# A change to a kernel

A Trainium2 kernel in Tile for eight cores. Each change is traced through the code before it is run; then its result is given, and at the end why.

## The kernel

This version passes the check below.

~~~python
import math
from contextlib import ExitStack
from concourse import mybir
FP32 = mybir.dt.float32
BF16 = mybir.dt.bfloat16
ALU = mybir.AluOpType
ACT = mybir.ActivationFunctionType
AX = mybir.AxisListType
E = 8
H = 16
CHUNKS = ((0, 1), (1, 2), (2, 4), (4, 6), (6, 8))
def input_shard_spec():
    return {"L0_attn_x": (("core_a", "core_b", "hbm"), None, None)}
def kernel(tc, ins, outs):
    nc = tc.nc
    out = outs[0]
    x_in = ins["L0_attn_x"]
    es = ExitStack()
    with es:
        const = es.enter_context(tc.sbuf_pool(name="const", bufs=1))
        work = es.enter_context(tc.sbuf_pool(name="work", bufs=1))
        hpool = es.enter_context(tc.sbuf_pool(name="hp", bufs=6))
        psA = es.enter_context(tc.psum_pool(name="psA", bufs=4))
        psB = es.enter_context(tc.psum_pool(name="psB", bufs=3))
        psC = es.enter_context(tc.psum_pool(name="psC", bufs=1))
        def A(name, shape=(128, 512), dt=FP32):
            return psA.tile(list(shape), dt, name=name, tag="A")
        def B(name, shape=(128, 128), dt=FP32):
            return psB.tile(list(shape), dt, name=name, tag="B")
        x0 = const.tile([128, 2, 128], BF16, name="x0")
        W1 = const.tile([128, E, 512], BF16, name="W1")
        Wl = const.tile([128, E, 512], BF16, name="Wl")
        W2 = const.tile([128, E, 4, 128], BF16, name="W2")
        wg = const.tile([128, E], BF16, name="wg")
        bgb = const.tile([128, E], BF16, name="bgb")
        b2r = const.tile([E, 128], BF16, name="b2r")
        wqkvo = const.tile([128, 4, 128], BF16, name="wqkvo")
        brow = const.tile([5, 128], BF16, name="brow")
        nwb = const.tile([128, 128], BF16, name="nwb")
        def row(nm):
            return ins[nm][:].rearrange("(o e) -> o e", o=1)
        w1d, w2d = ins["L0_ffn_W1"], ins["L0_ffn_W2"]
        nc.sync.dma_start(out=x0[:], in_=x_in[0].rearrange("(t p) d -> p t d", p=128))
        nc.scalar.dma_start(out=W1[127:128, :, :], in_=ins["L0_ffn_b1"][:, :].unsqueeze(0))
        nc.scalar.dma_start(out=wg[:], in_=ins["L0_ffn_w_gate"][:, :])
        for a, b in CHUNKS:
            nc.sync.dma_start(out=W1[0:127, a:b, :], in_=w1d[a:b, 0:127, :].rearrange("e d m -> d e m"))
            nc.scalar.dma_start(out=Wl[0:127, a:b, :], in_=w1d[a:b, 127, :].unsqueeze(0).to_broadcast([127, b - a, 512]))
            nc.sync.dma_start(out=W2[:, a:b], in_=w2d[a:b].rearrange("e (p t) d -> p e t d", t=4))
        for j, nm in enumerate(("Wq", "Wk", "Wv", "Wo")):
            nc.sync.dma_start(out=wqkvo[:, j, :], in_=ins["L0_attn_" + nm][:, :])
        identf = const.tile([128, 128], FP32, name="identf")
        nc.gpsimd.memset(identf[:], 0.0)
        nc.gpsimd.affine_select(out=identf[:], in_=identf[:], compare_op=ALU.not_equal, fill=1.0, base=0,
                                pattern=[[-1, 128]], channel_multiplier=1)
        mhalf = const.tile([128, 1], FP32, name="mhalf")
        nc.vector.memset(mhalf[:], -0.5)
        xTs = {}
        for k in ("a0", "a1", "b0", "b1"):
            xTs[k] = const.tile([128, 128], BF16, name="xT" + k)
            nc.vector.memset(xTs[k][:], 1.0)
        ident = const.tile([128, 128], BF16, name="ident")
        nc.vector.tensor_copy(ident[:], identf[:])
        wg32 = const.tile([128, E], FP32, name="wg32")
        nc.vector.tensor_copy(wg32[:], wg[:])
        nc.gpsimd.dma_start(out=bgb[:], in_=row("L0_ffn_b_gate").to_broadcast([128, E]))
        def rsqrt(var, eps, nm):
            v = work.tile([128, 1], FP32, name="v" + nm)
            r = work.tile([128, 1], FP32, name="r" + nm)
            nc.vector.tensor_scalar(v[:], var, eps[0], eps[1], ALU.mult, ALU.add)
            nc.gpsimd.tensor_tensor(r[:], v[:], mhalf[:], ALU.pow)
            return r
        def layer_stats(x, eps, nm):
            st = work.tile([128, 6], FP32, name="st" + nm)
            mv = work.tile([128, 2], FP32, name="mv" + nm)
            nc.vector.bn_stats(out=st[:], in_=x)
            nc.vector.bn_aggr(out=mv[:], in_=st[:])
            return mv, rsqrt(mv[:, 1:2], eps, nm)
        late = {}
        def ffn(x, dst, f, t):
            nm = "%s%d" % (f, t)
            mv, rs = layer_stats(x, (1.0, 1e-5), nm)
            xn = work.tile([128, 128], FP32, name="xn" + nm)
            nc.vector.tensor_scalar(xn[:], x, mv[:, 0:1], rs[:], ALU.subtract, ALU.mult)
            pt = B("pt" + nm)
            nc.tensor.transpose(pt[:], xn[:], identf[:])
            xT = xTs[nm]
            nc.vector.tensor_copy(xT[0:127, :], pt[0:127, :])
            xT32 = work.tile([128, 128], FP32, name="xT32" + nm)
            nc.scalar.copy(xT32[:], pt[:])
            yield
            hs = {}
            acc = work.tile([128, 128], FP32, name="acc" + nm)
            def up(e):
                ph = A("ph%d" % e + nm, (128, 4, 128))
                for mt in range(4):
                    nc.tensor.matmul(ph[:, mt, :], W1[:, e, mt::4], xT[:], start=True, stop=True)
                hs[e] = hpool.tile([128, 4, 128], BF16, name="h%d" % e + nm, tag="h%d" % t)
                nc.scalar.activation(hs[e][:], ph[:], ACT.Relu)
            up(0)
            yield
            pg = B("pg" + nm, (128, E))
            nc.tensor.matmul(pg[:], xT32[:], wg32[:], start=True, stop=True)
            lg = work.tile([128, E], FP32, name="lg" + nm)
            nc.vector.tensor_tensor(lg[:], pg[:], bgb[:], ALU.add)
            mx = work.tile([128, 8], FP32, name="mx" + nm)
            ix = work.tile([128, 8], mybir.dt.uint32, name="ix" + nm)
            nc.vector.max(mx[:], lg[:])
            nmx = work.tile([128, 1], FP32, name="nmx" + nm)
            nc.vector.tensor_scalar(nmx[:], mx[:, 0:1], -1.0, math.log(2.0), ALU.mult, ALU.add)
            se = work.tile([128, 1], FP32, name="se" + nm)
            ex = work.tile([128, E], FP32, name="ex" + nm)
            nc.scalar.activation(ex[:], lg[:], ACT.Exp, bias=nmx[:], accum_out=se[:])
            nc.vector.max_index(ix[:], mx[:], lg[:])
            ixf = work.tile([128, 1], FP32, name="ixf" + nm)
            nc.vector.tensor_copy(ixf[:], ix[:, 0:1])
            hp = work.tile([128, 1], FP32, name="hp" + nm)
            nc.vector.reciprocal(hp[:], se[:])
            w = work.tile([128, E], FP32, name="w" + nm)
            nc.vector.tensor_scalar(w[:], iota8[:], ixf[:], hp[:], ALU.is_equal, ALU.mult)
            up(1)
            yield
            def down(e):
                py = B("py%d" % e + nm)
                for mt in range(4):
                    nc.tensor.matmul(py[:], hs[e][:, mt, :], W2[:, e, mt, :], start=(mt == 0), stop=(mt == 3))
                o = dst if e == E - 1 else acc[:]
                nc.vector.scalar_tensor_tensor(o, py[:], w[:, e:e + 1], x if e == 0 else acc[:], ALU.mult, ALU.add)
            for s in range(2, E + 2):
                if s < E:
                    up(s)
                down(s - 2)
                if s == 4:
                    wb = work.tile([128, E], BF16, name="wb" + nm)
                    nc.vector.tensor_copy(wb[:], w[:])
                    pw = B("pw" + nm, (E, 128), BF16)
                    nc.tensor.transpose(pw[:], wb[:], ident[:])
                    wT = work.tile([E, 128], BF16, name="wT" + nm)
                    nc.vector.tensor_copy(wT[:], pw[:])
                    pc = B("pc" + nm)
                    nc.tensor.matmul(pc[:], wT[:], b2r[:], start=True, stop=True)
                    nc.vector.tensor_tensor(acc[:], pc[:], acc[:], ALU.add)
                yield
        iota8 = const.tile([128, E], FP32, name="iota8")
        x1 = [const.tile([128, 128], FP32, name="x1%d" % t) for t in range(2)]
        x2 = [const.tile([128, 128], FP32, name="x2%d" % t) for t in range(2)]
        mine = [const.tile([128, 128], BF16, name="mine%d" % t) for t in range(2)]
        f0 = ffn(x0[:, 0, :], x1[0][:], "a", 0)
        f1 = ffn(x0[:, 1, :], x1[1][:], "a", 1)
        next(f0)
        next(f1)
        nc.gpsimd.iota(iota8[:], pattern=[[1, E]], base=0, channel_multiplier=0, allow_small_or_imprecise_dtypes=True)
        nc.gpsimd.dma_start(out=b2r[:], in_=ins["L0_ffn_b2"][:, :])
        for j, nm in enumerate(("attn_bq", "attn_bk", "attn_bv", "attn_bo", "attn_norm_w")):
            nc.gpsimd.dma_start(out=brow[j:j + 1, :], in_=row("L0_" + nm))
        nc.gpsimd.dma_start(out=nwb[:], in_=row("L0_attn_norm_w").to_broadcast([128, 128]))
        keep = const.tile([128, 128], BF16, name="keep")
        nc.gpsimd.memset(keep[:], 1.0)
        nc.gpsimd.affine_select(out=keep[:], in_=keep[:], compare_op=ALU.is_ge, fill=0.0, base=0,
                                pattern=[[1, 128]], channel_multiplier=-1)
        va = [const.tile([128, H, 9], BF16, name="va%d" % t) for t in range(2)]
        for t in range(2):
            nc.gpsimd.memset(va[t][:], 1.0)
        fix = iter(CHUNKS)
        def shift():
            c = next(fix, None)
            if c is not None:
                a, b = c
                nc.vector.tensor_tensor(W1[0:127, a:b, :], W1[0:127, a:b, :], Wl[0:127, a:b, :], ALU.subtract)
        shift()
        next(f0)
        shift()
        next(f0)
        next(f1)
        shift()
        next(f0)
        next(f1)
        shift()
        next(f0)
        next(f1)
        shift()
        for _ in range(2):
            next(f0)
            next(f1)
        pw = A("pwT", (128, 4, 128), BF16)
        for j in range(4):
            nc.tensor.transpose(pw[:, j, :], wqkvo[:, j, :], ident[:])
        pbr = B("pbr", (128, 6), BF16)
        nc.tensor.transpose(pbr[:, 0:5], brow[:], ident[0:5, 0:5])
        bcol = const.tile([128, 6], FP32, name="bcol")
        nc.vector.tensor_copy(bcol[:, 0:5], pbr[:, 0:5])
        bcolb = const.tile([128, 6], BF16, name="bcolb")
        nc.vector.tensor_copy(bcolb[:, 0:5], pbr[:, 0:5])
        WT = const.tile([128, 4, 128], BF16, name="WT")
        nc.vector.tensor_scalar(WT[:, 0:3, :], pw[:, 0:3, :], bcol[:, 4:5], None, ALU.mult)
        nc.vector.tensor_copy(WT[:, 3, :], pw[:, 3, :])
        pbo = B("pbo")
        nc.tensor.matmul(pbo[:], bcolb[:, 2:3].to_broadcast([128, 128]), WT[:, 3, :], start=True, stop=False)
        nc.tensor.matmul(pbo[:], bcolb[:, 3:4].to_broadcast([128, 128]), ident[:], start=False, stop=True)
        bob = const.tile([128, 128], FP32, name="bob")
        nc.vector.tensor_copy(bob[:], pbo[:])
        jm = const.tile([128, 4], FP32, name="jm")
        nc.vector.tensor_reduce(jm[:], ident[:].rearrange("p (i j d) -> p j i d", i=4, j=4), AX.XY, ALU.add)
        jmb = const.tile([128, 4, 128], BF16, name="jmb")
        nc.gpsimd.tensor_copy(jmb[:], jm[:].unsqueeze(2).to_broadcast([128, 4, 128]))
        kT = [const.tile([128, 128], BF16, name="kT%d" % t) for t in range(2)]
        qT = [const.tile([128, 128], BF16, name="qT%d" % t) for t in range(2)]
        qz = [const.tile([128, 4, 128], BF16, name="qz%d" % t) for t in range(2)]
        res = [const.tile([128, 128], FP32, name="res%d" % t) for t in range(2)]
        def qkv(t):
            mv, rs = layer_stats(x1[t][:], (1.0 + 1e-6, 1e-11), "m%d" % t)
            xc = work.tile([128, 128], BF16, name="xc%d" % t)
            nc.vector.tensor_scalar(xc[:], x1[t][:], mv[:, 0:1], rs[:], ALU.subtract, ALU.mult)
            pt = B("ptm%d" % t, dt=BF16)
            nc.tensor.transpose(pt[:], xc[:], ident[:])
            xcT = work.tile([128, 128], BF16, name="xcT%d" % t)
            nc.vector.tensor_copy(xcT[:], pt[:])
            pk = B("pk%d" % t, (128, 2, 128))
            nc.tensor.matmul(pk[:, 0, :], WT[:, 0, :], xcT[:], start=True, stop=True)
            nc.tensor.matmul(pk[:, 1, :], WT[:, 1, :], xcT[:], start=True, stop=True)
            pv = B("pv%d" % t)
            nc.tensor.matmul(pv[:], xcT[:], WT[:, 2, :], start=True, stop=True)
            nc.vector.tensor_scalar(qT[t][:], pk[:, 0, :], bcol[:, 0:1], 8.0 ** -0.5, ALU.add, ALU.mult)
            nc.vector.tensor_tensor(qz[t][:], qT[t][:].unsqueeze(1).to_broadcast([128, 4, 128]), jmb[:], ALU.mult)
            nc.scalar.activation(kT[t][:], pk[:, 1, :], ACT.Identity, bias=bcol[:, 1:2])
            nc.scalar.copy(va[t][:, :, 0:8], pv[:].rearrange("p (h d) -> p h d", d=8))
            xa = work.tile([128, 128], FP32, name="xa%d" % t)
            nc.gpsimd.tensor_scalar(xa[:], x1[t][:], mv[:, 0:1], rs[:], ALU.subtract, ALU.mult)
            nc.gpsimd.tensor_tensor(xa[:], xa[:], nwb[:], ALU.mult)
            nc.gpsimd.tensor_tensor(xa[:], xa[:], bob[:], ALU.add)
            nc.gpsimd.tensor_tensor(res[t][:], xa[:], x1[t][:], ALU.add)
        po = {}
        def scores(t, i):
            r = slice(32 * i, 32 * i + 32)
            Ps = []
            for kt in range(t + 1):
                s = A("s%d%d%d" % (t, i, kt), (128, 4, 128))
                nc.tensor.matmul(s[:], kT[kt][r, :], qz[t][r, :, :], start=True, stop=True)
                P = hpool.tile([128, 4, 128], BF16, name="P%d%d%d" % (t, i, kt), tag="P")
                nc.scalar.activation(P[:], s[:], ACT.Exp)
                if kt == t:
                    nc.vector.tensor_tensor(P[:], P[:], keep[:].unsqueeze(1).to_broadcast([128, 4, 128]), ALU.mult)
                Ps.append(P)
            return Ps
        def values(t, i, Ps):
            for j in range(4):
                h = 4 * i + j
                for kt in range(t + 1):
                    nc.tensor.matmul(po[t][:, h, :], Ps[kt][:, j, :], va[kt][:, h, :], start=(kt == 0), stop=(kt == t))
        def post(t):
            rec = work.tile([128, H], FP32, name="rec%d" % t)
            nc.vector.reciprocal(rec[:], po[t][:, :, 8])
            ob = work.tile([128, H, 8], BF16, name="ob%d" % t)
            nc.vector.tensor_tensor(ob[:], po[t][:, :, 0:8], rec[:].unsqueeze(2).to_broadcast([128, H, 8]), ALU.mult)
            pt = B("pto%d" % t, dt=BF16)
            nc.tensor.transpose(pt[:], ob[:].rearrange("p h d -> p (h d)"), ident[:])
            oT = work.tile([128, 128], BF16, name="oT%d" % t)
            nc.vector.tensor_copy(oT[:], pt[:])
            pp = B("pp%d" % t)
            nc.tensor.matmul(pp[:], oT[:], WT[:, 3, :], start=True, stop=True)
            nc.vector.tensor_tensor(x2[t][:], pp[:], res[t][:], ALU.add)
        def attend(t):
            po[t] = psC.tile([128, H, 9], FP32, name="po%d" % t, tag="C")
            prev = None
            for i in range(4):
                Ps = scores(t, i)
                if prev is not None:
                    values(t, i - 1, prev)
                prev = Ps
            values(t, 3, prev)
        for _ in f0:
            next(f1, None)
        qkv(0)
        for _ in f1:
            pass
        attend(0)
        qkv(1)
        post(0)
        attend(1)
        g0 = ffn(x2[0][:], mine[0][:], "b", 0)
        g1 = ffn(x2[1][:], mine[1][:], "b", 1)
        next(g0)
        next(g0)
        next(g0)
        post(1)
        next(g0)
        next(g1)
        for _ in g0:
            pass
        def gather(t):
            every = const.tile([128, 8, 128], BF16, name="every%d" % t)
            with tc.collective(replica_groups=[list(range(8))], shared_outs=[every[:]], sems=1) as cc:
                (recv,) = cc.sems
                cc.remote_dma_broadcast_einops(every[:], mine[t][:], remote_sem=recv, repeat="R p f -> S p R f")
                cc.wait_inc(recv, 16, acquire=[every[:]])
            nc.sync.dma_start(out=out[:, 128 * t:128 * t + 128, :].rearrange("r p d -> p r d"), in_=every[:])
        for _ in g1:
            pass
        gather(0)
        gather(1)
~~~

## The check

Each version is built for the chip and then run in the instruction-level simulator with its race detector on. The run must end, and the outputs must be finite and agree with the reference within bounds. A version can fail by a data race, a semaphore race, a deadlock, NaN or inf, wrong values, a read of memory that it has not written, or a refusal by the build. The simulator fills memory that was never written with NaN and refuses most reads of bytes that still belong to an earlier tile. Tile gives a tile its slot at its first write; tiles of one tag take their slots in the order in which the code first writes them, while other ready work may be reordered; a deadlock over slots is found when the kernel is built. The race detector takes semaphore waits and drains, with what follows from them, as order. Queue order serves between TensorE's matmuls and transposes, except in the row-tile case below; on another engine it does not order a compute instruction's write after an earlier compute instruction's read, whatever the distance. It also counts as data races, when nothing orders them, two engines on one PSUM bank and 32-partition quadrant, reads included; two matmuls from different row tiles of one tiling mode into one bank and quadrant; and two Pool instructions in which different Q7 cores both read or both write the same 16 partitions, the cores being counted from each operand's start partition. A wait on an engine's compute instruction covers its earlier compute instructions. Most reads of SBUF or PSUM bytes last written under another tensor's name are refused, padding included.

## Change 1, to the kernel above

~~~diff
--- before.py
+++ after.py
@@ -7,8 +7,9 @@
 ACT = mybir.ActivationFunctionType
 AX = mybir.AxisListType
 E = 8
+WARM = 8
 H = 16
-CHUNKS = ((0, 1), (1, 2), (2, 4), (4, 6), (6, 8))
+NB = 4
 def input_shard_spec():
     return {"L0_attn_x": (("core_a", "core_b", "hbm"), None, None)}
 def kernel(tc, ins, outs):
@@ -27,266 +28,303 @@
             return psA.tile(list(shape), dt, name=name, tag="A")
         def B(name, shape=(128, 128), dt=FP32):
             return psB.tile(list(shape), dt, name=name, tag="B")
-        x0 = const.tile([128, 2, 128], BF16, name="x0")
-        W1 = const.tile([128, E, 512], BF16, name="W1")
-        Wl = const.tile([128, E, 512], BF16, name="Wl")
-        W2 = const.tile([128, E, 4, 128], BF16, name="W2")
-        wg = const.tile([128, E], BF16, name="wg")
-        bgb = const.tile([128, E], BF16, name="bgb")
-        b2r = const.tile([E, 128], BF16, name="b2r")
-        wqkvo = const.tile([128, 4, 128], BF16, name="wqkvo")
-        brow = const.tile([5, 128], BF16, name="brow")
-        nwb = const.tile([128, 128], BF16, name="nwb")
-        def row(nm):
-            return ins[nm][:].rearrange("(o e) -> o e", o=1)
-        w1d, w2d = ins["L0_ffn_W1"], ins["L0_ffn_W2"]
-        nc.sync.dma_start(out=x0[:], in_=x_in[0].rearrange("(t p) d -> p t d", p=128))
-        nc.scalar.dma_start(out=W1[127:128, :, :], in_=ins["L0_ffn_b1"][:, :].unsqueeze(0))
-        nc.scalar.dma_start(out=wg[:], in_=ins["L0_ffn_w_gate"][:, :])
-        for a, b in CHUNKS:
-            nc.sync.dma_start(out=W1[0:127, a:b, :], in_=w1d[a:b, 0:127, :].rearrange("e d m -> d e m"))
-            nc.scalar.dma_start(out=Wl[0:127, a:b, :], in_=w1d[a:b, 127, :].unsqueeze(0).to_broadcast([127, b - a, 512]))
-            nc.sync.dma_start(out=W2[:, a:b], in_=w2d[a:b].rearrange("e (p t) d -> p e t d", t=4))
-        for j, nm in enumerate(("Wq", "Wk", "Wv", "Wo")):
-            nc.sync.dma_start(out=wqkvo[:, j, :], in_=ins["L0_attn_" + nm][:, :])
-        identf = const.tile([128, 128], FP32, name="identf")
-        nc.gpsimd.memset(identf[:], 0.0)
-        nc.gpsimd.affine_select(out=identf[:], in_=identf[:], compare_op=ALU.not_equal, fill=1.0, base=0,
-                                pattern=[[-1, 128]], channel_multiplier=1)
-        mhalf = const.tile([128, 1], FP32, name="mhalf")
-        nc.vector.memset(mhalf[:], -0.5)
-        xTs = {}
-        for k in ("a0", "a1", "b0", "b1"):
-            xTs[k] = const.tile([128, 128], BF16, name="xT" + k)
-            nc.vector.memset(xTs[k][:], 1.0)
-        ident = const.tile([128, 128], BF16, name="ident")
-        nc.vector.tensor_copy(ident[:], identf[:])
-        wg32 = const.tile([128, E], FP32, name="wg32")
-        nc.vector.tensor_copy(wg32[:], wg[:])
-        nc.gpsimd.dma_start(out=bgb[:], in_=row("L0_ffn_b_gate").to_broadcast([128, E]))
-        def rsqrt(var, eps, nm):
-            v = work.tile([128, 1], FP32, name="v" + nm)
-            r = work.tile([128, 1], FP32, name="r" + nm)
-            nc.vector.tensor_scalar(v[:], var, eps[0], eps[1], ALU.mult, ALU.add)
-            nc.gpsimd.tensor_tensor(r[:], v[:], mhalf[:], ALU.pow)
-            return r
-        def layer_stats(x, eps, nm):
-            st = work.tile([128, 6], FP32, name="st" + nm)
-            mv = work.tile([128, 2], FP32, name="mv" + nm)
-            nc.vector.bn_stats(out=st[:], in_=x)
-            nc.vector.bn_aggr(out=mv[:], in_=st[:])
-            return mv, rsqrt(mv[:, 1:2], eps, nm)
-        late = {}
-        def ffn(x, dst, f, t):
-            nm = "%s%d" % (f, t)
-            mv, rs = layer_stats(x, (1.0, 1e-5), nm)
-            xn = work.tile([128, 128], FP32, name="xn" + nm)
-            nc.vector.tensor_scalar(xn[:], x, mv[:, 0:1], rs[:], ALU.subtract, ALU.mult)
-            pt = B("pt" + nm)
-            nc.tensor.transpose(pt[:], xn[:], identf[:])
-            xT = xTs[nm]
-            nc.vector.tensor_copy(xT[0:127, :], pt[0:127, :])
-            xT32 = work.tile([128, 128], FP32, name="xT32" + nm)
-            nc.scalar.copy(xT32[:], pt[:])
-            yield
-            hs = {}
-            acc = work.tile([128, 128], FP32, name="acc" + nm)
-            def up(e):
-                ph = A("ph%d" % e + nm, (128, 4, 128))
-                for mt in range(4):
-                    nc.tensor.matmul(ph[:, mt, :], W1[:, e, mt::4], xT[:], start=True, stop=True)
-                hs[e] = hpool.tile([128, 4, 128], BF16, name="h%d" % e + nm, tag="h%d" % t)
-                nc.scalar.activation(hs[e][:], ph[:], ACT.Relu)
-            up(0)
-            yield
-            pg = B("pg" + nm, (128, E))
-            nc.tensor.matmul(pg[:], xT32[:], wg32[:], start=True, stop=True)
-            lg = work.tile([128, E], FP32, name="lg" + nm)
-            nc.vector.tensor_tensor(lg[:], pg[:], bgb[:], ALU.add)
-            mx = work.tile([128, 8], FP32, name="mx" + nm)
-            ix = work.tile([128, 8], mybir.dt.uint32, name="ix" + nm)
-            nc.vector.max(mx[:], lg[:])
-            nmx = work.tile([128, 1], FP32, name="nmx" + nm)
-            nc.vector.tensor_scalar(nmx[:], mx[:, 0:1], -1.0, math.log(2.0), ALU.mult, ALU.add)
-            se = work.tile([128, 1], FP32, name="se" + nm)
-            ex = work.tile([128, E], FP32, name="ex" + nm)
-            nc.scalar.activation(ex[:], lg[:], ACT.Exp, bias=nmx[:], accum_out=se[:])
-            nc.vector.max_index(ix[:], mx[:], lg[:])
-            ixf = work.tile([128, 1], FP32, name="ixf" + nm)
-            nc.vector.tensor_copy(ixf[:], ix[:, 0:1])
-            hp = work.tile([128, 1], FP32, name="hp" + nm)
-            nc.vector.reciprocal(hp[:], se[:])
-            w = work.tile([128, E], FP32, name="w" + nm)
-            nc.vector.tensor_scalar(w[:], iota8[:], ixf[:], hp[:], ALU.is_equal, ALU.mult)
-            up(1)
-            yield
-            def down(e):
-                py = B("py%d" % e + nm)
-                for mt in range(4):
-                    nc.tensor.matmul(py[:], hs[e][:, mt, :], W2[:, e, mt, :], start=(mt == 0), stop=(mt == 3))
-                o = dst if e == E - 1 else acc[:]
-                nc.vector.scalar_tensor_tensor(o, py[:], w[:, e:e + 1], x if e == 0 else acc[:], ALU.mult, ALU.add)
-            for s in range(2, E + 2):
-                if s < E:
-                    up(s)
-                down(s - 2)
-                if s == 4:
-                    wb = work.tile([128, E], BF16, name="wb" + nm)
-                    nc.vector.tensor_copy(wb[:], w[:])
-                    pw = B("pw" + nm, (E, 128), BF16)
-                    nc.tensor.transpose(pw[:], wb[:], ident[:])
-                    wT = work.tile([E, 128], BF16, name="wT" + nm)
-                    nc.vector.tensor_copy(wT[:], pw[:])
-                    pc = B("pc" + nm)
-                    nc.tensor.matmul(pc[:], wT[:], b2r[:], start=True, stop=True)
-                    nc.vector.tensor_tensor(acc[:], pc[:], acc[:], ALU.add)
-                yield
-        iota8 = const.tile([128, E], FP32, name="iota8")
-        x1 = [const.tile([128, 128], FP32, name="x1%d" % t) for t in range(2)]
-        x2 = [const.tile([128, 128], FP32, name="x2%d" % t) for t in range(2)]
-        mine = [const.tile([128, 128], BF16, name="mine%d" % t) for t in range(2)]
-        f0 = ffn(x0[:, 0, :], x1[0][:], "a", 0)
-        f1 = ffn(x0[:, 1, :], x1[1][:], "a", 1)
-        next(f0)
-        next(f1)
-        nc.gpsimd.iota(iota8[:], pattern=[[1, E]], base=0, channel_multiplier=0, allow_small_or_imprecise_dtypes=True)
-        nc.gpsimd.dma_start(out=b2r[:], in_=ins["L0_ffn_b2"][:, :])
-        for j, nm in enumerate(("attn_bq", "attn_bk", "attn_bv", "attn_bo", "attn_norm_w")):
-            nc.gpsimd.dma_start(out=brow[j:j + 1, :], in_=row("L0_" + nm))
-        nc.gpsimd.dma_start(out=nwb[:], in_=row("L0_attn_norm_w").to_broadcast([128, 128]))
-        keep = const.tile([128, 128], BF16, name="keep")
-        nc.gpsimd.memset(keep[:], 1.0)
-        nc.gpsimd.affine_select(out=keep[:], in_=keep[:], compare_op=ALU.is_ge, fill=0.0, base=0,
-                                pattern=[[1, 128]], channel_multiplier=-1)
-        va = [const.tile([128, H, 9], BF16, name="va%d" % t) for t in range(2)]
-        for t in range(2):
-            nc.gpsimd.memset(va[t][:], 1.0)
-        fix = iter(CHUNKS)
-        def shift():
-            c = next(fix, None)
-            if c is not None:
-                a, b = c
-                nc.vector.tensor_tensor(W1[0:127, a:b, :], W1[0:127, a:b, :], Wl[0:127, a:b, :], ALU.subtract)
-        shift()
-        next(f0)
-        shift()
-        next(f0)
-        next(f1)
-        shift()
-        next(f0)
-        next(f1)
-        shift()
-        next(f0)
-        next(f1)
-        shift()
-        for _ in range(2):
-            next(f0)
-            next(f1)
-        pw = A("pwT", (128, 4, 128), BF16)
-        for j in range(4):
-            nc.tensor.transpose(pw[:, j, :], wqkvo[:, j, :], ident[:])
-        pbr = B("pbr", (128, 6), BF16)
-        nc.tensor.transpose(pbr[:, 0:5], brow[:], ident[0:5, 0:5])
-        bcol = const.tile([128, 6], FP32, name="bcol")
-        nc.vector.tensor_copy(bcol[:, 0:5], pbr[:, 0:5])
-        bcolb = const.tile([128, 6], BF16, name="bcolb")
-        nc.vector.tensor_copy(bcolb[:, 0:5], pbr[:, 0:5])
-        WT = const.tile([128, 4, 128], BF16, name="WT")
-        nc.vector.tensor_scalar(WT[:, 0:3, :], pw[:, 0:3, :], bcol[:, 4:5], None, ALU.mult)
-        nc.vector.tensor_copy(WT[:, 3, :], pw[:, 3, :])
-        pbo = B("pbo")
-        nc.tensor.matmul(pbo[:], bcolb[:, 2:3].to_broadcast([128, 128]), WT[:, 3, :], start=True, stop=False)
-        nc.tensor.matmul(pbo[:], bcolb[:, 3:4].to_broadcast([128, 128]), ident[:], start=False, stop=True)
-        bob = const.tile([128, 128], FP32, name="bob")
-        nc.vector.tensor_copy(bob[:], pbo[:])
-        jm = const.tile([128, 4], FP32, name="jm")
-        nc.vector.tensor_reduce(jm[:], ident[:].rearrange("p (i j d) -> p j i d", i=4, j=4), AX.XY, ALU.add)
-        jmb = const.tile([128, 4, 128], BF16, name="jmb")
-        nc.gpsimd.tensor_copy(jmb[:], jm[:].unsqueeze(2).to_broadcast([128, 4, 128]))
-        kT = [const.tile([128, 128], BF16, name="kT%d" % t) for t in range(2)]
-        qT = [const.tile([128, 128], BF16, name="qT%d" % t) for t in range(2)]
-        qz = [const.tile([128, 4, 128], BF16, name="qz%d" % t) for t in range(2)]
-        res = [const.tile([128, 128], FP32, name="res%d" % t) for t in range(2)]
-        def qkv(t):
-            mv, rs = layer_stats(x1[t][:], (1.0 + 1e-6, 1e-11), "m%d" % t)
-            xc = work.tile([128, 128], BF16, name="xc%d" % t)
-            nc.vector.tensor_scalar(xc[:], x1[t][:], mv[:, 0:1], rs[:], ALU.subtract, ALU.mult)
-            pt = B("ptm%d" % t, dt=BF16)
-            nc.tensor.transpose(pt[:], xc[:], ident[:])
-            xcT = work.tile([128, 128], BF16, name="xcT%d" % t)
-            nc.vector.tensor_copy(xcT[:], pt[:])
-            pk = B("pk%d" % t, (128, 2, 128))
-            nc.tensor.matmul(pk[:, 0, :], WT[:, 0, :], xcT[:], start=True, stop=True)
-            nc.tensor.matmul(pk[:, 1, :], WT[:, 1, :], xcT[:], start=True, stop=True)
-            pv = B("pv%d" % t)
-            nc.tensor.matmul(pv[:], xcT[:], WT[:, 2, :], start=True, stop=True)
-            nc.vector.tensor_scalar(qT[t][:], pk[:, 0, :], bcol[:, 0:1], 8.0 ** -0.5, ALU.add, ALU.mult)
-            nc.vector.tensor_tensor(qz[t][:], qT[t][:].unsqueeze(1).to_broadcast([128, 4, 128]), jmb[:], ALU.mult)
-            nc.scalar.activation(kT[t][:], pk[:, 1, :], ACT.Identity, bias=bcol[:, 1:2])
-            nc.scalar.copy(va[t][:, :, 0:8], pv[:].rearrange("p (h d) -> p h d", d=8))
-            xa = work.tile([128, 128], FP32, name="xa%d" % t)
-            nc.gpsimd.tensor_scalar(xa[:], x1[t][:], mv[:, 0:1], rs[:], ALU.subtract, ALU.mult)
-            nc.gpsimd.tensor_tensor(xa[:], xa[:], nwb[:], ALU.mult)
-            nc.gpsimd.tensor_tensor(xa[:], xa[:], bob[:], ALU.add)
-            nc.gpsimd.tensor_tensor(res[t][:], xa[:], x1[t][:], ALU.add)
-        po = {}
-        def scores(t, i):
-            r = slice(32 * i, 32 * i + 32)
-            Ps = []
-            for kt in range(t + 1):
-                s = A("s%d%d%d" % (t, i, kt), (128, 4, 128))
-                nc.tensor.matmul(s[:], kT[kt][r, :], qz[t][r, :, :], start=True, stop=True)
-                P = hpool.tile([128, 4, 128], BF16, name="P%d%d%d" % (t, i, kt), tag="P")
-                nc.scalar.activation(P[:], s[:], ACT.Exp)
-                if kt == t:
-                    nc.vector.tensor_tensor(P[:], P[:], keep[:].unsqueeze(1).to_broadcast([128, 4, 128]), ALU.mult)
-                Ps.append(P)
-            return Ps
-        def values(t, i, Ps):
+        with tc.manual_schedule():
+            x0 = const.tile([128, 2, 128], BF16, name="x0")
+            W1 = const.tile([128, E, 512], BF16, name="W1")
+            wl = const.tile([1, NB, 512], BF16, name="wl")
+            Wl = const.tile([128, E - NB, 512], BF16, name="Wl")
+            W2 = const.tile([128, E, 4, 128], BF16, name="W2")
+            wg = const.tile([128, E], BF16, name="wg")
+            bgb = const.tile([128, E], BF16, name="bgb")
+            b2r = const.tile([E, 128], BF16, name="b2r")
+            wqkvo = const.tile([128, 4, 128], BF16, name="wqkvo")
+            brow = const.tile([5, 128], BF16, name="brow")
+            nwb = const.tile([128, 128], BF16, name="nwb")
+            def row(nm):
+                return ins[nm][:].rearrange("(o e) -> o e", o=1)
+            w1d, w2d = ins["L0_ffn_W1"], ins["L0_ffn_W2"]
+            def load1(a, b):
+                nc.sync.dma_start(out=W1[0:127, a:b, :], in_=w1d[a:b, 0:127, :].rearrange("e d m -> d e m"))
+            def load2(a, b):
+                nc.sync.dma_start(out=W2[:, a:b], in_=w2d[a:b].rearrange("e (p t) d -> p e t d", t=4))
+            nc.sync.dma_start(out=x0[:], in_=x_in[0].rearrange("(t p) d -> p t d", p=128))
+            nc.sync.dma_start(out=wl[:], in_=w1d[0:NB, 127, :].unsqueeze(0))
+            load1(0, 2)
+            nc.sync.dma_start(out=wg[:], in_=ins["L0_ffn_w_gate"][:, :])
+            nc.sync.dma_start(out=W1[127:128, :, :], in_=ins["L0_ffn_b1"][:, :].unsqueeze(0))
+            nc.sync.dma_start(out=bgb[:], in_=row("L0_ffn_b_gate").to_broadcast([128, E]))
+            load2(0, 2)
+            load1(2, 4)
+            load2(2, 4)
+            load1(4, 6)
+            nc.sync.dma_start(out=Wl[0:127], in_=w1d[NB:E, 127, :].unsqueeze(0).to_broadcast([127, E - NB, 512]))
+            load2(4, 6)
+            load1(6, 8)
+            load2(6, 8)
+            for j, nm in enumerate(("Wq", "Wk", "Wv", "Wo")):
+                nc.sync.dma_start(out=wqkvo[:, j, :], in_=ins["L0_attn_" + nm][:, :])
+            zero = const.tile([128, 512], BF16, name="zero")
+            nc.vector.memset(zero[:], 0.0)
+            mhalf = const.tile([128, 1], FP32, name="mhalf")
+            nc.vector.memset(mhalf[:], -0.5)
+            warm = work.tile([128, 1], FP32, name="warm")
+            nc.scalar.activation(warm[:], mhalf[:], ACT.Exp)
+            ones = const.tile([1, 128], BF16, name="ones")
+            nc.vector.memset(ones[:], 1.0)
+            xTs = {}
+            for k in ("a0", "a1", "b0", "b1"):
+                xTs[k] = const.tile([128, 128], BF16, name="xT" + k)
+                nc.vector.memset(xTs[k][:], 1.0)
+            identf = const.tile([128, 128], FP32, name="identf")
+            nc.gpsimd.memset(identf[:], 0.0)
+            nc.gpsimd.affine_select(out=identf[:], in_=identf[:], compare_op=ALU.not_equal, fill=1.0, base=0,
+                                    pattern=[[-1, 128]], channel_multiplier=1)
+            iota8 = const.tile([128, E], FP32, name="iota8")
+            nc.gpsimd.iota(iota8[:], pattern=[[1, E]], base=0, channel_multiplier=0, allow_small_or_imprecise_dtypes=True)
+            ident = const.tile([128, 128], BF16, name="ident")
+            wg32 = const.tile([128, E], FP32, name="wg32")
+            pz = A("pz")
+            for _ in range(WARM):
+                nc.tensor.matmul(pz[:], zero[:, 0:128], zero[:], start=True, stop=True)
+            def rsqrt(var, eps, nm):
+                v = work.tile([128, 1], FP32, name="v" + nm)
+                r = work.tile([128, 1], FP32, name="r" + nm)
+                nc.vector.tensor_scalar(v[:], var, eps[0], eps[1], ALU.mult, ALU.add)
+                nc.gpsimd.tensor_tensor(r[:], v[:], mhalf[:], ALU.pow)
+                return r
+            def layer_stats(x, eps, nm):
+                st = work.tile([128, 6], FP32, name="st" + nm)
+                mv = work.tile([128, 2], FP32, name="mv" + nm)
+                nc.vector.bn_stats(out=st[:], in_=x)
+                nc.vector.bn_aggr(out=mv[:], in_=st[:])
+                return mv, rsqrt(mv[:, 1:2], eps, nm)
+            def ffn(x, dst, f, t):
+                nm = "%s%d" % (f, t)
+                mv, rs = layer_stats(x, (1.0, 1e-5), nm)
+                yield
+                xn = work.tile([128, 128], FP32, name="xn" + nm)
+                nc.vector.tensor_scalar(xn[:], x, mv[:, 0:1], rs[:], ALU.subtract, ALU.mult)
+                pt = B("pt" + nm)
+                nc.tensor.transpose(pt[:], xn[:], identf[:])
+                yield
+                xT = xTs[nm]
+                nc.vector.tensor_copy(xT[0:127, :], pt[0:127, :])
+                xT32 = work.tile([128, 128], FP32, name="xT32" + nm)
+                nc.scalar.copy(xT32[:], pt[:])
+                yield
+                hs = {}
+                acc = work.tile([128, 128], FP32, name="acc" + nm)
+                def up(e):
+                    ph = A("ph%d" % e + nm, (128, 4, 128))
+                    for mt in range(4):
+                        nc.tensor.matmul(ph[:, mt, :], W1[:, e, mt::4], xT[:], start=True, stop=True)
+                    hs[e] = hpool.tile([128, 4, 128], BF16, name="h%d" % e + nm, tag="h%d" % t)
+                    nc.scalar.activation(hs[e][:], ph[:], ACT.Relu)
+                up(0)
+                yield
+                pg = B("pg" + nm, (128, E))
+                nc.tensor.matmul(pg[:], xT32[:], wg32[:], start=True, stop=True)
+                lg = work.tile([128, E], FP32, name="lg" + nm)
+                nc.vector.tensor_tensor(lg[:], pg[:], bgb[:], ALU.add)
+                mx = work.tile([128, 8], FP32, name="mx" + nm)
+                ix = work.tile([128, 8], mybir.dt.uint32, name="ix" + nm)
+                nc.vector.max(mx[:], lg[:])
+                nmx = work.tile([128, 1], FP32, name="nmx" + nm)
+                nc.vector.tensor_scalar(nmx[:], mx[:, 0:1], -1.0, math.log(2.0), ALU.mult, ALU.add)
+                se = work.tile([128, 1], FP32, name="se" + nm)
+                ex = work.tile([128, E], FP32, name="ex" + nm)
+                nc.scalar.activation(ex[:], lg[:], ACT.Exp, bias=nmx[:], accum_out=se[:])
+                up(1)
+                yield
+                nc.vector.max_index(ix[:], mx[:], lg[:])
+                ixf = work.tile([128, 1], FP32, name="ixf" + nm)
+                nc.vector.tensor_copy(ixf[:], ix[:, 0:1])
+                hp = work.tile([128, 1], FP32, name="hp" + nm)
+                nc.vector.reciprocal(hp[:], se[:])
+                w = work.tile([128, E], FP32, name="w" + nm)
+                nc.vector.tensor_scalar(w[:], iota8[:], ixf[:], hp[:], ALU.is_equal, ALU.mult)
+                def down(e):
+                    py = B("py%d" % e + nm)
+                    for mt in range(4):
+                        nc.tensor.matmul(py[:], hs[e][:, mt, :], W2[:, e, mt, :], start=(mt == 0), stop=(mt == 3))
+                    o = dst if e == E - 1 else acc[:]
+                    nc.vector.scalar_tensor_tensor(o, py[:], w[:, e:e + 1], x if e == 0 else acc[:], ALU.mult, ALU.add)
+                for s in range(2, E + 2):
+                    if s < E:
+                        up(s)
+                    down(s - 2)
+                    if s == 4:
+                        wb = work.tile([128, E], BF16, name="wb" + nm)
+                        nc.vector.tensor_copy(wb[:], w[:])
+                        pw = B("pw" + nm, (E, 128), BF16)
+                        nc.tensor.transpose(pw[:], wb[:], ident[:])
+                        wT = work.tile([E, 128], BF16, name="wT" + nm)
+                        nc.vector.tensor_copy(wT[:], pw[:])
+                        pc = B("pc" + nm)
+                        nc.tensor.matmul(pc[:], wT[:], b2r[:], start=True, stop=True)
+                        nc.vector.tensor_tensor(acc[:], pc[:], acc[:], ALU.add)
+                    yield
+            def shift(e):
+                if e < NB:
+                    pl = A("pl%d" % e)
+                    nc.tensor.matmul(pl[:], ones[:], wl[:, e, :], start=True, stop=True)
+                    nc.vector.tensor_tensor(W1[0:127, e, :], W1[0:127, e, :], pl[0:127, :], ALU.subtract)
+                else:
+                    nc.vector.tensor_tensor(W1[0:127, e, :], W1[0:127, e, :], Wl[0:127, e - NB, :], ALU.subtract)
+            x1 = [const.tile([128, 128], FP32, name="x1%d" % t) for t in range(2)]
+            x2 = [const.tile([128, 128], FP32, name="x2%d" % t) for t in range(2)]
+            mine = [const.tile([128, 128], BF16, name="mine%d" % t) for t in range(2)]
+            f0 = ffn(x0[:, 0, :], x1[0][:], "a", 0)
+            f1 = ffn(x0[:, 1, :], x1[1][:], "a", 1)
+            def run(*gens):
+                for g in gens:
+                    next(g, None)
+            nc.vector.tensor_copy(ident[:], identf[:])
+            run(f0, f1)
+            nc.gpsimd.dma_start(out=b2r[:], in_=ins["L0_ffn_b2"][:, :])
+            for j, nm in enumerate(("attn_bq", "attn_bk", "attn_bv", "attn_bo", "attn_norm_w")):
+                nc.gpsimd.dma_start(out=brow[j:j + 1, :], in_=row("L0_" + nm))
+            nc.gpsimd.dma_start(out=nwb[:], in_=row("L0_attn_norm_w").to_broadcast([128, 128]))
+            keep = const.tile([128, 128], BF16, name="keep")
+            nc.gpsimd.memset(keep[:], 1.0)
+            nc.gpsimd.affine_select(out=keep[:], in_=keep[:], compare_op=ALU.is_ge, fill=0.0, base=0,
+                                    pattern=[[1, 128]], channel_multiplier=-1)
+            va = [const.tile([128, H, 9], BF16, name="va%d" % t) for t in range(2)]
+            for t in range(2):
+                nc.gpsimd.memset(va[t][:], 1.0)
+            nc.vector.tensor_copy(wg32[:], wg[:])
+            shift(0)
+            run(f0, f1)
+            shift(1)
+            run(f0, f1)
+            run(f0)
+            run(f1)
+            shift(2)
+            run(f0)
+            run(f1)
+            shift(3)
+            run(f0, f1)
+            shift(4)
+            run(f0, f1)
+            shift(5)
+            run(f0, f1)
+            shift(6)
+            run(f0, f1)
+            shift(7)
+            run(f0, f1)
+            pw = A("pwT", (128, 4, 128), BF16)
             for j in range(4):
-                h = 4 * i + j
+                nc.tensor.transpose(pw[:, j, :], wqkvo[:, j, :], ident[:])
+            pbr = B("pbr", (128, 6), BF16)
+            nc.tensor.transpose(pbr[:, 0:5], brow[:], ident[0:5, 0:5])
+            bcol = const.tile([128, 6], FP32, name="bcol")
+            nc.vector.tensor_copy(bcol[:, 0:5], pbr[:, 0:5])
+            bcolb = const.tile([128, 6], BF16, name="bcolb")
+            nc.vector.tensor_copy(bcolb[:, 0:5], pbr[:, 0:5])
+            WT = const.tile([128, 4, 128], BF16, name="WT")
+            nc.vector.tensor_scalar(WT[:, 0:3, :], pw[:, 0:3, :], bcol[:, 4:5], None, ALU.mult)
+            nc.vector.tensor_copy(WT[:, 3, :], pw[:, 3, :])
+            pbo = B("pbo")
+            nc.tensor.matmul(pbo[:], bcolb[:, 2:3].to_broadcast([128, 128]), WT[:, 3, :], start=True, stop=False)
+            nc.tensor.matmul(pbo[:], bcolb[:, 3:4].to_broadcast([128, 128]), ident[:], start=False, stop=True)
+            bob = const.tile([128, 128], FP32, name="bob")
+            nc.vector.tensor_copy(bob[:], pbo[:])
+            jm = const.tile([128, 4], FP32, name="jm")
+            nc.vector.tensor_reduce(jm[:], ident[:].rearrange("p (i j d) -> p j i d", i=4, j=4), AX.XY, ALU.add)
+            jmb = const.tile([128, 4, 128], BF16, name="jmb")
+            nc.gpsimd.tensor_copy(jmb[:], jm[:].unsqueeze(2).to_broadcast([128, 4, 128]))
+            kT = [const.tile([128, 128], BF16, name="kT%d" % t) for t in range(2)]
+            qT = [const.tile([128, 128], BF16, name="qT%d" % t) for t in range(2)]
+            qz = [const.tile([128, 4, 128], BF16, name="qz%d" % t) for t in range(2)]
+            res = [const.tile([128, 128], FP32, name="res%d" % t) for t in range(2)]
+            def qkv(t):
+                mv, rs = layer_stats(x1[t][:], (1.0 + 1e-6, 1e-11), "m%d" % t)
+                yield
+                xc = work.tile([128, 128], BF16, name="xc%d" % t)
+                nc.vector.tensor_scalar(xc[:], x1[t][:], mv[:, 0:1], rs[:], ALU.subtract, ALU.mult)
+                pt = B("ptm%d" % t, dt=BF16)
+                nc.tensor.transpose(pt[:], xc[:], ident[:])
+                yield
+                xcT = work.tile([128, 128], BF16, name="xcT%d" % t)
+                nc.vector.tensor_copy(xcT[:], pt[:])
+                pk = B("pk%d" % t, (128, 2, 128))
+                nc.tensor.matmul(pk[:, 0, :], WT[:, 0, :], xcT[:], start=True, stop=True)
+                nc.tensor.matmul(pk[:, 1, :], WT[:, 1, :], xcT[:], start=True, stop=True)
+                pv = B("pv%d" % t)
+                nc.tensor.matmul(pv[:], xcT[:], WT[:, 2, :], start=True, stop=True)
+                yield
+                nc.vector.tensor_scalar(qT[t][:], pk[:, 0, :], bcol[:, 0:1], 8.0 ** -0.5, ALU.add, ALU.mult)
+                nc.scalar.activation(kT[t][:], pk[:, 1, :], ACT.Identity, bias=bcol[:, 1:2])
+                nc.vector.tensor_tensor(qz[t][:], qT[t][:].unsqueeze(1).to_broadcast([128, 4, 128]), jmb[:], ALU.mult)
+                nc.scalar.copy(va[t][:, :, 0:8], pv[:].rearrange("p (h d) -> p h d", d=8))
+                xa = work.tile([128, 128], FP32, name="xa%d" % t)
+                nc.gpsimd.tensor_scalar(xa[:], x1[t][:], mv[:, 0:1], rs[:], ALU.subtract, ALU.mult)
+                nc.gpsimd.tensor_tensor(xa[:], xa[:], nwb[:], ALU.mult)
+                nc.gpsimd.tensor_tensor(xa[:], xa[:], bob[:], ALU.add)
+                nc.gpsimd.tensor_tensor(res[t][:], xa[:], x1[t][:], ALU.add)
+                yield
+            po = {}
+            def scores(t, i):
+                r = slice(32 * i, 32 * i + 32)
+                Ps = []
                 for kt in range(t + 1):
-                    nc.tensor.matmul(po[t][:, h, :], Ps[kt][:, j, :], va[kt][:, h, :], start=(kt == 0), stop=(kt == t))
-        def post(t):
-            rec = work.tile([128, H], FP32, name="rec%d" % t)
-            nc.vector.reciprocal(rec[:], po[t][:, :, 8])
-            ob = work.tile([128, H, 8], BF16, name="ob%d" % t)
-            nc.vector.tensor_tensor(ob[:], po[t][:, :, 0:8], rec[:].unsqueeze(2).to_broadcast([128, H, 8]), ALU.mult)
-            pt = B("pto%d" % t, dt=BF16)
-            nc.tensor.transpose(pt[:], ob[:].rearrange("p h d -> p (h d)"), ident[:])
-            oT = work.tile([128, 128], BF16, name="oT%d" % t)
-            nc.vector.tensor_copy(oT[:], pt[:])
-            pp = B("pp%d" % t)
-            nc.tensor.matmul(pp[:], oT[:], WT[:, 3, :], start=True, stop=True)
-            nc.vector.tensor_tensor(x2[t][:], pp[:], res[t][:], ALU.add)
-        def attend(t):
-            po[t] = psC.tile([128, H, 9], FP32, name="po%d" % t, tag="C")
-            prev = None
-            for i in range(4):
-                Ps = scores(t, i)
-                if prev is not None:
-                    values(t, i - 1, prev)
-                prev = Ps
-            values(t, 3, prev)
-        for _ in f0:
-            next(f1, None)
-        qkv(0)
-        for _ in f1:
-            pass
-        attend(0)
-        qkv(1)
-        post(0)
-        attend(1)
-        g0 = ffn(x2[0][:], mine[0][:], "b", 0)
-        g1 = ffn(x2[1][:], mine[1][:], "b", 1)
-        next(g0)
-        next(g0)
-        next(g0)
-        post(1)
-        next(g0)
-        next(g1)
-        for _ in g0:
-            pass
+                    s = A("s%d%d%d" % (t, i, kt), (128, 4, 128))
+                    nc.tensor.matmul(s[:], kT[kt][r, :], qz[t][r, :, :], start=True, stop=True)
+                    P = hpool.tile([128, 4, 128], BF16, name="P%d%d%d" % (t, i, kt), tag="P")
+                    nc.scalar.activation(P[:], s[:], ACT.Exp)
+                    if kt == t:
+                        nc.vector.tensor_tensor(P[:], P[:], keep[:].unsqueeze(1).to_broadcast([128, 4, 128]), ALU.mult)
+                    Ps.append(P)
+                return Ps
+            def values(t, i, Ps):
+                for j in range(4):
+                    h = 4 * i + j
+                    for kt in range(t + 1):
+                        nc.tensor.matmul(po[t][:, h, :], Ps[kt][:, j, :], va[kt][:, h, :], start=(kt == 0), stop=(kt == t))
+            def post(t):
+                rec = work.tile([128, H], FP32, name="rec%d" % t)
+                nc.vector.reciprocal(rec[:], po[t][:, :, 8])
+                ob = work.tile([128, H, 8], BF16, name="ob%d" % t)
+                nc.vector.tensor_tensor(ob[:], po[t][:, :, 0:8], rec[:].unsqueeze(2).to_broadcast([128, H, 8]), ALU.mult)
+                pt = B("pto%d" % t, dt=BF16)
+                nc.tensor.transpose(pt[:], ob[:].rearrange("p h d -> p (h d)"), ident[:])
+                yield
+                oT = work.tile([128, 128], BF16, name="oT%d" % t)
+                nc.vector.tensor_copy(oT[:], pt[:])
+                pp = B("pp%d" % t)
+                nc.tensor.matmul(pp[:], oT[:], WT[:, 3, :], start=True, stop=True)
+                yield
+                nc.vector.tensor_tensor(x2[t][:], pp[:], res[t][:], ALU.add)
+            def attend(t):
+                po[t] = psC.tile([128, H, 9], FP32, name="po%d" % t, tag="C")
+                prev = None
+                for i in range(4):
+                    Ps = scores(t, i)
+                    yield
+                    if prev is not None:
+                        values(t, i - 1, prev)
+                    prev = Ps
+                yield
+                values(t, 3, prev)
+            q0, q1, a0, a1, p0, p1 = qkv(0), qkv(1), attend(0), attend(1), post(0), post(1)
+            for _ in f0:
+                next(f1, None)
+            run(q0, f1, q0, f1, q0, f1, q0, f1)
+            for _ in f1:
+                pass
+            run(q0, q1, a0, q1, a0, a0, q1, a0, q1, a0, q1)
+            for _ in a0:
+                pass
+            g0 = ffn(x2[0][:], mine[0][:], "b", 0)
+            g1 = ffn(x2[1][:], mine[1][:], "b", 1)
+            run(a1, p0, a1, p0, p0, a1, g0, a1, g0, a1, g0, a1, g0, g0)
+            for _ in a1:
+                pass
+            run(p1, g0, p1, g0, p1, g0, g1, g0, g1, g0, g1)
+            for _ in g0:
+                pass
+            for _ in g1:
+                pass
         def gather(t):
             every = const.tile([128, 8, 128], BF16, name="every%d" % t)
             with tc.collective(replica_groups=[list(range(8))], shared_outs=[every[:]], sems=1) as cc:
@@ -294,7 +332,5 @@
                 cc.remote_dma_broadcast_einops(every[:], mine[t][:], remote_sem=recv, repeat="R p f -> S p R f")
                 cc.wait_inc(recv, 16, acquire=[every[:]])
             nc.sync.dma_start(out=out[:, 128 * t:128 * t + 128, :].rearrange("r p d -> p r d"), in_=every[:])
-        for _ in g1:
-            pass
         gather(0)
         gather(1)
~~~

### Trace

1. The diff, hunk by hunk.
   - Constants: `CHUNKS` is gone; `WARM = 8` and `NB = 4` are added.
   - Scheduling: everything up to the gathers moves inside `with tc.manual_schedule():`.
   - Loads: `Wl` shrinks to experts 4–7, a new `wl` `[1, 4, 512]` holds experts 0–3's last row, and nearly all loads go on the sync queue, `bgb` included.
   - Setup: `zero`, `warm`, `ones` are new; `iota8` is filled earlier; `pz` (tag A) takes eight warm-up matmuls.
   - `ffn`: two more yields in front, and the routing tail moves behind the yield after `up(1)`.
   - `shift(e)`: one expert per call; for e<4 through a PSUM tile `pl` (tag A).
   - `qkv`, `post`, `attend` become generators, interleaved by `run`.
   - End: the last `for _ in g1` moves before `gather`; the gathers are unchanged.

2. Loads. `nc.sync.dma_start(out=wl[:], in_=w1d[0:NB, 127, :].unsqueeze(0))` gives `[1,4,512]` on both sides. `Wl[0:127]` is `[127,4,512]` and its source `w1d[NB:E, 127, :]` broadcasts to the same shape. `load1` and `load2` cover 0–2, 2–4, 4–6, 6–8, so all eight experts of `W1` and `W2` are written. `W1[127:128]` comes from `b1`. Could `bgb` on the sync queue be a cast, which the Trainium skill's DMA page allows only from GpSimd? The passing code brings x, W1, b1 and the gate weight into BF16 tiles through sync or scalar, so those are bf16 in DRAM; `b_gate`'s dtype is not printed, but nothing sets it apart from `b1`. A small doubt stays.

3. New setup operands. `zero` is memset before `pz` reads it; `pz` is `[128,512]` fp32, exactly 2 KiB, one bank. Its eight matmuls all have K=128 and start=True, on one engine and one row tile, and nobody reads `pz`. `warm` reads `mhalf`, which is memset two lines above. `ones` is memset before `shift`. PSUM pools remain 4+3+1 = 8 banks. SBUF: `Wl` drops 4 KiB; `wl` (4 KiB) and `zero` (1 KiB) roughly return it. Growth is small.

4. `shift(0)`: `nc.tensor.matmul(pl[:], ones[:], wl[:, e, :], ...)` has K=1, M=128, N=512, so each row of `pl` is 1·W1[e,127,:]. That is a bf16 value held exactly in fp32. The following subtract has one SBUF and one PSUM input, within the one-PSUM-input limit, and writes SBUF. `pl[0:127]` lies inside the 128 written rows. For e=4, `Wl[0:127, 0, :]`; for e=7, index 3, which is expert 7. The values equal the old subtraction's. Could the K=1 matmul and a K=128 matmul in a recycled A bank count as different row tiles of one tiling mode? They are different modes, and `pl` is read before its slot is passed on.

5. `ffn` trips. Step 1 stats, 2 transpose, 3 copies, 4 `up(0)`, 5 gate and `up(1)`, 6 routing with `up(2)`, `down(0)`, 7 `up(3)`, 8 `up(4)` and b2, 9 `up(5)`, 10 `up(6)`, 11 `up(7)`, 12 `down(6)`, 13 `down(7)`. Is any expert used before its shift? shift(0) precedes step 2, shift(1) step 3, shift(2) step 5, shift(3) step 6, shift(4) step 7, shift(5) step 8, shift(6) step 9, shift(7) step 10. Thus `up(2)` at step 6 follows shift(2), `up(4)` at step 8 follows shift(4), `up(7)` at step 11 follows shift(7). None is early or doubled: the second FFN calls no `shift`.

6. Other reads of that part. `wg32` is copied before step 2 and read at step 5. `iota8` is filled in the setup and read at step 6. `se`, written by `ex`'s activation at step 5, is read at step 6. `ident` is copied before the first `run`. `b2r` is traced before step 8.

7. Hand-over to attention. Ten steps each have run when `for _ in f0` starts; it runs f0 and f1 through 11, 12, 13, so both `x1` tiles are written. `run` uses `next(g, None)`, so extra calls on the finished f1 do nothing. q0 takes four steps and writes kT[0], qz[0], va[0], res[0]. Then q1 step 1, a0 scores(0,0), q1 step 2, a0 scores(0,1), a0 values(0,0) and scores(0,2), q1 step 3, and so on; q1 step 4 comes before any of a1. `for _ in a0` ends with values(0,3), so `po[0]` is complete before p0.

8. The single C slot is the first deadlock suspect. a1's first step calls `psC.tile` for `po[1]` while `po[0]` is unread. The slot is taken only at the first write. Order: a1 scores(1,0), p0 step 1 (both reads of `po[0]`), a1 scores(1,1), p0 steps 2 and 3, a1 values(1,0), which writes `po[1]`. The reads lie ahead of the write, so the wait points backwards. `x2[0]` is written in p0 step 3 before g0 step 1.

9. The tail. a1's sixth step runs values(1,3) before g0's fourth; p1 step 1 then reads a complete `po[1]`. p1 step 3 writes `x2[1]`; g1 step 1 follows after one g0 step. `for _ in g0` and `for _ in g1` finish both `mine` tiles before `gather`.

10. Does fixed order make a slot cycle in tag B with three slots? Tiles that cross a yield: `pta0`, `pta1` together (2); `ptm` until the next q step, then `pk` and `pv` (2); `pto1`, with `py0b0` consumed at once, then `pp1` with `py1b0`; `ptb1` with `py4b0`. Taken even in rotation, `py1b0` reuses `pto1`'s slot after p1 step 2 read it, and `pwb0` at g0 step 8 may reuse `pp1`'s after p1 step 3. Each reuse follows the last read in program order.

11. Tags A, P and h. Every A tile is consumed by the instruction lines right behind it; `pz` has no reader. P has six slots: a1 holds at most scores(1,i-1) and scores(1,i), four tiles, and values(1,i-1) is traced before scores(1,i+1). h tags hold about three of six.

12. PSUM sharing. `pt` is read by vector and scalar, `pk` by vector then scalar; within one tensor Tile orders same-bank pairs of two engines. Scores at K=32 on different row tiles go into separate A tiles, each read by an Exp before its slot is reused. Heads in `po` are closed one after the other, so a later start clears bits only, not finished sums.

13. Pool. The in-place `xa` chain and `identf`'s memset followed by `affine_select` all start at partition 0, so the same cores touch the same partitions. The moved `iota` writes its own tile. `manual_schedule`'s inner workings are not printed; no line of the block carries a hand-written semaphore, so it can only be read as fixing order with Tile's own waits kept.

14. Weighing. No read precedes its writer, every slot wait points backwards, and the arithmetic is unchanged. The riskiest new access is the write of `po[1]` into the one C slot, closed by p0's first step running before a1's third. What remains is the unseen scheduler block and `b_gate`'s dtype. A pass is expected.

Verdict before the run: it passes the check (chance of passing: 85 in 100).

### Result

The version passed the check.

## Why change 1 passed

A near version read memory that it had not written, or went out of bounds:

~~~text
concourse.bass_interp.WorkerFailure: Worker process crashed during simulation: 1 (exit code 1), 2 (exit code 1), 3 (exit code 1), 4 (exit code 1), 5 (exit code 1), 6 (exit code 1), 7 (exit code 1), 8 (exit code 1)
Worker 1 raised RuntimeError: Attempt to read data for sbuf tensor b2r_121 (id: 13) accessed memory that's uninitialized
(The other workers' errors are in this exception's `raised`, and on stderr.)
~~~

From that version to this one:

~~~diff
--- before.py
+++ after.py
@@ -182,23 +182,4 @@
             nc.vector.tensor_copy(ident[:], identf[:])
             run(f0, f1)
-            nc.vector.tensor_copy(wg32[:], wg[:])
-            shift(0)
-            run(f0, f1)
-            shift(1)
-            run(f0, f1)
-            run(f0)
-            run(f1)
-            shift(2)
-            run(f0)
-            run(f1)
-            shift(3)
-            run(f0, f1)
-            shift(4)
-            run(f0, f1)
-            shift(5)
-            run(f0, f1)
-            shift(6)
-            run(f0, f1)
-            shift(7)
             nc.gpsimd.dma_start(out=b2r[:], in_=ins["L0_ffn_b2"][:, :])
             for j, nm in enumerate(("attn_bq", "attn_bk", "attn_bv", "attn_bo", "attn_norm_w")):
@@ -212,4 +193,23 @@
             for t in range(2):
                 nc.gpsimd.memset(va[t][:], 1.0)
+            nc.vector.tensor_copy(wg32[:], wg[:])
+            shift(0)
+            run(f0, f1)
+            shift(1)
+            run(f0, f1)
+            run(f0)
+            run(f1)
+            shift(2)
+            run(f0)
+            run(f1)
+            shift(3)
+            run(f0, f1)
+            shift(4)
+            run(f0, f1)
+            shift(5)
+            run(f0, f1)
+            shift(6)
+            run(f0, f1)
+            shift(7)
             run(f0, f1)
             pw = A("pwT", (128, 4, 128), BF16)
~~~

The order that differs between the two versions matters at `b2r`. `ffn` reads it in `nc.tensor.matmul(pc[:], wT[:], b2r[:], ...)`, under `if s == 4`. Five yields come first, then s=2 and s=3, so s=4 is the generator's eighth step.

The passing version issues `nc.gpsimd.dma_start(out=b2r[:], ...)` right after the first `run(f0, f1)`, seven steps ahead of that read. Tile, which tracks dependencies from the accesses as traced, can then make the matmul wait for the load.

The near version places the load after `shift(7)`. By then each generator has run nine steps: one, then one after each of `shift(0)` and `shift(1)`, the separate pair, one after `shift(2)`, and one after each of `shift(3)` to `shift(6)`. The eighth, after `shift(5)`, multiplies by `b2r` before any instruction writes it, so no write stands before the read to wait for. The message names exactly that tile: "sbuf tensor b2r_121 ... uninitialized". Moving the block below the loads cures it.

The other tiles loaded or filled there (`brow`, `nwb`, `keep`, `va`) are read only after each generator's tenth step, so they come early enough in both versions. The rule is the checker's (most reads of unwritten memory are refused). The single C slot for `po` is also kept right, by p0's first step preceding `values(1, 0)`.

On a chip. No chip run of this version is shown, and a pass in the simulator leaves that open.

The trace in hindsight. Step 6 decided it: "`b2r` is traced before step 8" is the very order the near version broke, and step 5's count puts the b2 matmul at step 8. The closing step ranked `po[1]` as riskiest instead, though that order also holds.

Step 10 is false in its list "Tiles that cross a yield": it omits `pto0`, `pp0` and `ptb0`, which also stay live over one; each is read on its generator's next step, so its conclusion stands. Step 11's "right behind it" is inexact for `pwT`, which is read only after the `pbr` lines; no other A tile is taken in between, so that conclusion stands too.

The result settles the open doubts of steps 2 and 13: the build accepted the sync-queue load of `bgb`, and the unseen `manual_schedule` block kept the needed waits in the simulator. Step 4's "They are different modes" rested on a guess; the pass shows no race reported there, not the mode.

To carry over. When generator steps are interleaved by hand around loads, count the step at which each loaded tile is first read and check that its load is written earlier in the code.
